# A change to a kernel

A Trainium2 kernel in raw Bass for eight cores. Each change is traced through the code before it is run; then its result is given, and at the end why.

## The inputs

From the reference program:

~~~python
kernel_name = 'mk_seq_postln_d1_jaxref_2048_b321e4'
~~~

The reference program's inputs, by name, type and shape, before any split over the cores:

~~~text
L0_attn_hidden_states: float32 [8, 2048, 2048]
L0_attn_q_a_w: float32 [1536, 2048]
L0_attn_q_a_ln_w: float32 [1536]
L0_attn_q_b_w: float32 [3072, 1536]
L0_attn_kv_a_w: float32 [576, 2048]
L0_attn_kv_a_ln_w: float32 [512]
L0_attn_kv_b_w: float32 [4096, 512]
L0_attn_o_w: float32 [2048, 2048]
L0_ffn_gate_w: float32 [5632, 2048]
L0_ffn_up_w: float32 [5632, 2048]
L0_ffn_down_w: float32 [2048, 5632]
L0_ffn_gate_s: float32 [5632]
L0_ffn_up_s: float32 [5632]
L0_ffn_down_s: float32 [2048]
~~~

## The kernel

This version passes the check below. Parts that the changes do not touch are left out, as marked.

~~~python
import numpy as np
from contextlib import ExitStack
import concourse.bass as bass
import concourse.mybir as mybir
from concourse.bass_utils import run_bass_kernel_spmd
F32 = mybir.dt.float32
BF16 = mybir.dt.bfloat16
AX = mybir.AxisListType.X
AF = mybir.ActivationFunctionType
ALU = mybir.AluOpType
D = 2048
H = 16
NOPE, ROPE, VD = 128, 64, 128
QHD = NOPE + ROPE
QL = 1536
LAT = 512
KVA = LAT + ROPE
INTER = 5632
EPS_RMS = 1e-6
EPS_LN = 1e-5
DC = D // 128
QLC = QL // 128
LATC = LAT // 128
IC = INTER // 128
HALF = IC // 2
NEG = -1.0e30
def after(eng, sem, count):
    if count > 0:
# ... lines 29 to 334 stand in the diff
        def sb(name, shape, dt=BF16):
            return es.enter_context(nc.sbuf_tensor(name, list(shape), dt))
        def ps(name, shape):
            return es.enter_context(nc.psum_tensor(name, list(shape), F32))
        kfm = sb("kfm", [128, S])
        vtm = sb("vtm", [128, S])
        kvw = [sb(f"kvw3_{i}", [128, LAT]) for i in range(3)]
        Ebuf = [sb(f"Ebuf{i}", [128, S]) for i in range(2)]
        PTsb = [sb(f"PTsb{i}", [128, 512]) for i in range(2)]
        Dg = [sb(f"Dg{i}", [128, 128]) for i in range(2)]
        pPT = [ps("pPT0", [128, 512]), ps("pPT1", [128, 512])]
        pS = ps("pS", [128, S])
# ... lines 347 to 349 left out
        NR = len(ring)
        stage, stats, cI, cMask, kln = T["stage"], T["stats"], T["cI"], T["cMask"], T["kln_c"]
        c_fm, kpe, Q_all, OX = T["c_fm"], T["kpe_lo"], T["Q_all"], T["OX"]
        (st0, st1, kvcast, kprod, k_out, vprod, v_out, score, mx, negmax, expd, rowsum, rsum, diag, ptr, pt_out,
         pv, o_out, kpe_mv, kpe_hi) = open_sems(
            nc, es, "a3_st0 a3_st1 a3_kvcast a3_kprod a3_k_out a3_vprod a3_v_out a3_score a3_mx a3_negmax"
            " a3_expd a3_rowsum a3_rsum a3_diag a3_ptr a3_pt_out a3_pv a3_o_out a3_kpe_mv a3_kpe_hi")
        landed = [st0, st1]
# ... lines 358 to 360 left out
        def width(qc, g):
            return min(512, (qc + 1) * 128 - g * 512)
        with nc.Block(no_gpsimd_drain=True) as blk:
            @blk.sync
            def _(sp):
                for h in range(H):
                    for j, src in enumerate((io["kvbk_l"][h], io["kvbv_l"][h])):
                        n = 2 * h + j
                        after(sp, kvcast, 4 * (n - 1))
                        sp.dma_start(out=stage[n % 2][:], in_=src).then_inc(landed[n % 2], 16)
            @blk.gpsimd
            def _(gp):
                gp.wait_ge(score, 8 * G)
                gp.dma_start(out=kpe[64:128, :], in_=kpe[0:64, :]).then_inc(kpe_mv, 16)
            @blk.tensor
            def _(pe):
# ... lines 377 to 380 left out
                def keys(h):
                    w = kvw[(2 * h) % 3]
                    pe.wait_ge(kvcast, 8 * h + 4)
                    for piece in range(NP):
                        b = piece % 2
                        take_bank(b)
                        for l in range(LATC):
                            mm = pe.matmul(pPT[b][:], w[:, l * 128:(l + 1) * 128],
# ... lines 389 to 392 left out
                def values(h):
                    w = kvw[(2 * h + 1) % 3]
                    pe.wait_ge(kvcast, 8 * h + 8)
                    for t in range(TC):
                        b = t % 2
                        take_bank(b)
                        for l in range(LATC):
                            mm = pe.matmul(pPT[b][:, 0:128], c_fm[:, l * S + t * 128:l * S + (t + 1) * 128],
# ... lines 401 to 549 left out
def out_projection(nc, io, T, S):
    TC = S // 128
    with ExitStack() as es:
        def sb(name, shape, dt=BF16):
            return es.enter_context(nc.sbuf_tensor(name, list(shape), dt))
# ... lines 555 to 558 left out
        junk = sb("junk4", [128, D])
        own = [sb(f"stg_a4{i}", [128, 1024], F32) for i in range(2)]
        pOP = es.enter_context(nc.psum_tensor("pOP", [128, D], F32))
        pTR = es.enter_context(nc.psum_tensor("pTR4", [128, 512], F32))
        stage, stats, cI, OX = T["stage"], T["stats"], T["cI"], T["OX"]
# ... lines 564 to 567 left out
        landed, own_landed, x_in = [st0, st1], [own0, own1], [x_in0, x_in1]
        with nc.Block(no_gpsimd_drain=True) as blk:
            @blk.sync
            def _(sp):
                n = 0
                for d in range(0, DC, 2):
                    for c in range(0, D, 512):
                        after(sp, cast, n - 1)
                        sp.dma_start(out=stage[n % 2][:], in_=io["ow_l"][d][:, c:c + 512]).then_inc(landed[n % 2], 16)
                        n += 1
            @blk.gpsimd
            def _(gp):
                for t in range(TC):
                    after(gp, resid, t - 1)
                    gp.dma_start(out=xst[t % 2][:], in_=io["x"][t * 128:(t + 1) * 128, :]).then_inc(x_in[t % 2], 16)
            @blk.tensor
            def _(pe):
                def transposes(t):
                    pe.wait_ge(applied, t + 1)
                    for d4 in range(4):
                        after(pe, xevict, 4 * t + d4)
                        for dd in range(4):
                            c = (d4 * 4 + dd) * 128
                            mm = pe.matmul(pTR[:, dd * 128:(dd + 1) * 128], x1tm[t % 2][:, c:c + 128], cI[:],
                                           start=True, stop=True)
                        mm.then_inc(xpose, 1)
# ... lines 594 to 665 left out
def ffn(nc, io, T, S, out_hbm):
    NG = S // 512
    with ExitStack() as es:
        def sb(name, shape, dt=BF16):
            return es.enter_context(nc.sbuf_tensor(name, list(shape), dt))
        def ps(name, shape):
            return es.enter_context(nc.psum_tensor(name, list(shape), F32))
# ... lines 673 to 691 left out
        stats, OX = T["stats"], T["OX"]
# ... lines 693 to 697 left out
        HW = INTER // 2
# ... lines 699 to 717 left out
        with nc.Block(no_gpsimd_drain=True) as blk:
            @blk.sync
            def _(sp):
                sp.dma_start(out=cIf[:], in_=io["ident"]).then_inc(scales, 16)
                sp.dma_start(out=gates[:], in_=io["gates_c"]).then_inc(scales, 16)
                sp.dma_start(out=ups[:], in_=io["ups_c"]).then_inc(scales, 16)
                sp.dma_start(out=downs[:], in_=io["downs_c"]).then_inc(scales, 16)
                n = 0
                for kind, grp, i in tiles():
                    src = io["gate_l"][i] if kind == "gu" else io["down_c"][i][:, 0:HW]
                    for c, cc in (gu_cols if kind == "gu" else d_cols):
                        after(sp, act_cast, n - 2)
                        sp.dma_start(out=sst[n % 3][:, 0:cc], in_=src[:, c:c + cc]).then_inc(s_in[n % 3], 16)
                        n += 1
# ... lines 732 to 747 left out
                def transposes(grp, do):
                    k = grp * DC + do
                    pe.wait_ge(x2_ok, k + 1)
                    after(pe, x2t, k)
                    for tc in range(4):
                        mm = pe.matmul(pT2[:, tc * 128:(tc + 1) * 128], x2f[do % 2][:, tc * 128:(tc + 1) * 128],
                                       cIf[:], start=True, stop=True)
                    mm.then_inc(tr, 1)
# ... lines 756 to 788 left out
            def _(act):
# ... lines 790 to 804 left out
                for grp in range(NG):
# ... lines 806 to 817 left out
                    for tc in range(4):
# ... lines 819 to 822 left out
                        act.activation(outst[:], T["x2tm_of"](x2tm, tc), AF.Square, bias=stats[:, 11:12],
                                       accum_out=stats[:, 12:13]).then_inc(square, 1)
# ... lines 825 to 827 left out
            def _(dve):
                n = [0]
                def cast_tile(kind, grp, i):
                    if kind == "gu":
                        after(dve, up_mm, grp * IC + i - 1 if i >= 2 else grp * IC)
                        dst, cols = ubf[i % 2], gu_cols
                    else:
                        after(dve, down_mm, 2 * (grp * DC + i))
                        dst, cols = dbf[1], d_cols
# ... lines 837 to 848 left out
                for grp in range(NG):
                    c0 = grp * 512
                    for ii in range(IC):
# ... lines 852 to 856 left out
                        dve.scalar_tensor_tensor(tmid[:], pG[ii % 2][:], gates[:, ii:ii + 1], sig[:],
                                                 op0=ALU.mult, op1=ALU.mult).then_inc(mid, 1)
# ... lines 859 to 862 left out
                        dve.scalar_tensor_tensor(h_fm[:, ii * 512:(ii + 1) * 512], pU[ii % 2][:], ups[:, ii:ii + 1],
                                                 tmid[:], op0=ALU.mult, op1=ALU.mult).then_inc(hdn, 1)
# ... lines 865 to 868 left out
                    for do in range(DC):
# ... lines 870 to 874 left out
                        dve.scalar_tensor_tensor(x2f[do % 2][:], pD[do % 2][:], downs[:, do:do + 1],
                                                 OX[:, do * S + c0:do * S + c0 + 512],
                                                 op0=ALU.mult, op1=ALU.add).then_inc(x2_ok, 1)
# ... lines 878 to 880 left out
                    for tc in range(4):
# ... lines 882 to 884 left out
                        dve.reduce_sum(stats[:, 10:11], row, axis=AX).then_inc(sums, 1)
                        dve.wait_ge(sums, t + 1)
                        dve.tensor_scalar_mul(stats[:, 11:12], stats[:, 10:11], -1.0 / D).then_inc(negmean, 1)
                        dve.tensor_scalar_mul(stats[:, 14:15], stats[:, 10:11], 1.0 / D).then_inc(mean, 1)
                        dve.wait_ge(square, t + 1)
                        dve.tensor_scalar(stats[:, 13:14], stats[:, 12:13], 1.0 / D, EPS_LN,
                                          op0=ALU.mult, op1=ALU.add).then_inc(var, 1)
                        dve.wait_ge(var, t + 1)
                        dve.reciprocal(stats[:, 13:14], stats[:, 13:14]).then_inc(recip, 1)
                        dve.wait_ge(root, t + 1)
                        dve.wait_ge(mean, t + 1)
                        dve.tensor_scalar(outst[:], row, stats[:, 14:15], stats[:, 13:14],
                                          op0=ALU.subtract, op1=ALU.mult).then_inc(applied, 1)
def build_program(S=2048):
# ... lines 899 to 909 stand in the diff
    out_hbm = nc.dram_tensor("out", [S, D], F32, kind="ExternalOutput").ap()
    with ExitStack() as es:
        def sb(stack, name, shape, dt=BF16, **kw):
            return stack.enter_context(nc.sbuf_tensor(name, list(shape), dt, **kw))
# ... lines 914 to 936 stand in the diff
    return nc
def _host_prep(inputs, S=2048):
    ac = np.ascontiguousarray
    qb = inputs["L0_attn_q_b_w"]
    kvb = inputs["L0_attn_kv_b_w"]
    gate_w = inputs["L0_ffn_gate_w"]
    up_w = inputs["L0_ffn_up_w"]
# ... lines 944 to 956 stand in the diff
                     .transpose(0, 2, 1, 3).reshape(H, 128, LAT))
    d["kvbv_l"] = ac(vv.transpose(0, 2, 1).reshape(H, LATC, 128, 128)
                     .transpose(0, 2, 1, 3).reshape(H, 128, LAT))
    d["ow_l"] = ac(o_w.T.reshape(DC, 128, D))
    d["gate_l"] = ac(gate_w.reshape(IC, 128, DC, 128).transpose(0, 3, 2, 1)
                     .reshape(IC, 128, D))
    d["up_l"] = ac(up_w.reshape(IC, 128, DC, 128).transpose(0, 3, 2, 1)
                   .reshape(IC, 128, D))
    d["down_c"] = ac(down_w.reshape(DC, 128, IC, 128).transpose(0, 3, 2, 1)
# ... lines 966 to 978 left out
    r2 = np.zeros((128, 128), dtype=np.float32)
    r2[0:64, 0:64] = r64
    r2[64:128, 64:128] = r64
    d["rotT"] = ac(r2.T)
    inv_freq = (np.float32(1.0) /
                (np.float32(10000.0) **
                 (np.arange(0, ROPE, 2, dtype=np.float32) / np.float32(ROPE))))
    tpos = np.arange(S, dtype=np.float32)
    freqs = np.outer(tpos, inv_freq).astype(np.float32)
# ... lines 988 to 995 stand in the diff
        d[k] = d[k].astype(np.float32, copy=False)
    return d
def kernel(**inputs):
    x = np.asarray(inputs["L0_attn_hidden_states"])
    B, S, _ = x.shape
    shared = _host_prep(inputs, S=S)
    nc = build_program(S=S)
    in_maps = []
# ... lines 1004 to 1009 stand in the diff
                     for b in range(B)], 0)
~~~

## The check

Each version is built for the chip and then run in the instruction-level simulator with its race detector on. The run must end, and the outputs must be finite and agree with the reference within bounds. A version can fail by a data race, a semaphore race, a deadlock, NaN or inf, wrong values, a read of memory that it has not written, or a refusal by the build. The simulator fills memory that was never written with NaN and refuses most reads of bytes that still belong to an earlier tile.

## Change 1, to the kernel above

~~~diff
--- before.py
+++ after.py
@@ -29,306 +29,279 @@
         eng.wait_ge(sem, count)
 def open_sems(nc, es, names):
     return [es.enter_context(nc.semaphore(n)) for n in names.split()]
-def projections(nc, io, T, S):
-    TC = S // 128
+def latent(nc, io, T, S):
+    NP = S // 512
+    NX = 7
+    NR = 3
     with ExitStack() as es:
         def sb(name, shape, dt=BF16):
             return es.enter_context(nc.sbuf_tensor(name, list(shape), dt))
-        def ps(name, shape):
-            return es.enter_context(nc.psum_tensor(name, list(shape), F32))
-        qa_w = sb("qa_w_bf", [128, DC * QL])
-        kva_w = sb("kva_w_bf", [128, DC * KVA])
-        cos_tm = sb("cos_tm_sb", [128, TC * ROPE], F32)
-        sins_tm = sb("sins_tm_sb", [128, TC * ROPE], F32)
-        x_tm = [sb(f"x_tm_bf{i}", [128, D]) for i in range(2)]
-        x_fm = [sb(f"x0fm_t{i}", [128, D]) for i in range(2)]
-        rq_tm = sb("rq_tm", [128, QL])
-        ckv_tm = sb("ckv_tm", [128, LAT])
-        kpe_sc = sb("kpe_sc", [128, ROPE], F32)
-        kpe_r1 = sb("kpe_r1", [128, ROPE], F32)
-        kpe_r2 = sb("kpe_r2", [128, ROPE], F32)
-        kpe_bf = sb("kpe_bf", [128, ROPE])
-        junk = sb("junk", [128, D])
-        pQA = ps("pQA", [128, QL])
-        pCKV = ps("pCKV", [128, LAT])
-        pKPE = ps("pKPE", [128, 64])
-        pTR = [ps("pTR", [128, 512]), ps("pTR2", [128, 512])]
-        stage, stats, cI, cMask, scl, rql = T["stage"], T["stats"], T["cI"], T["cMask"], T["scl"], T["rql"]
-        c_fm, kpe_lo, rmsqa = T["c_fm"], T["kpe_lo"], T["rmsqa_fm"]
-        (st0, st1, cast, rope_in, xpose, xevict, proj, square, meansq, recip, root, normed,
-         kpe_ev, kpe_rot, kpe_ok, init, scl_in, scl_ok) = open_sems(nc, es, (
-            "a1_st0 a1_st1 a1_cast a1_rope_in a1_xpose a1_xevict a1_proj a1_square a1_meansq a1_recip"
-            " a1_root a1_normed a1_kpe_ev a1_kpe_rot a1_kpe_ok a1_init a1_scl_in a1_scl_ok"))
-        landed = [st0, st1]
-        pieces = [(io["ident"], cI, 0, 128), (io["mask"], cMask, 0, 128)]
-        for d in range(DC):
-            pieces += [(io["qa_wT"][d * 128:(d + 1) * 128, c:c + 512], qa_w, d * QL + c, 512)
-                       for c in range(0, QL, 512)]
-        for d in range(DC):
-            pieces += [(io["kva_wT"][d * 128:(d + 1) * 128, 0:512], kva_w, d * KVA, 512),
-                       (io["kva_wT"][d * 128:(d + 1) * 128, 512:KVA], kva_w, d * KVA + 512, 64)]
-        NW = len(pieces)
-        for t in range(TC):
-            pieces += [(io["x"][t * 128:(t + 1) * 128, c:c + 512], x_tm[t % 2], c, 512)
-                       for c in range(0, D, 512)]
-        def x_group(t, d4):
-            return 4 * t + d4 + 5 * max(t - 1, 0)
-        def epi_group(t, j):
-            return 9 * t + 8 + j if t + 1 < TC else 9 * t + 4 + j
+        Q_all, rqa, c_fm, kpe_lo, cI, cMask = T["Q_all"], T["rqa_fm"], T["c_fm"], T["kpe_lo"], T["cI"], T["cMask"]
+        qln, kln = T["qln_c"], T["kln_c"]
+        qa_w = [Q_all[:, j * D:(j + 1) * D] for j in range(QLC)]
+        kv_w = [Q_all[:, (QLC + j) * D:(QLC + j + 1) * D] for j in range(LATC)]
+        pe_w = Q_all[:, (QLC + LATC) * D:(QLC + LATC) * D + DC * ROPE]
+        x0 = (QLC + LATC) * D + DC * ROPE
+        xq = [Q_all[:, x0 + i * 2048:x0 + (i + 1) * 2048] for i in range(NX)]
+        qbw = [sb(f"qbw{i}", [128, QL]) for i in range(NR)]
+        cosf = sb("cosf", [128, S])
+        sinf = sb("sinf", [128, S])
+        cRotT = sb("cRotT", [128, 128])
+        rot32 = sb("rot32", [128, 128], F32)
+        ones = sb("ones32", [128, 128], F32)
+        rbc = sb("rbc", [128, S], F32)
+        kcos = sb("kcos", [64, 512], F32)
+        ksin = sb("ksin", [64, 512], F32)
+        kraw = sb("kraw", [128, 512], F32)
+        accC = sb("accC", [128, 512], F32)
+        accQ = sb("accQ", [128, 512], F32)
+        sq = [sb(f"sq{i}", [128, 512], F32) for i in range(2)]
+        rc = sb("rc", [128, 512], F32)
+        P = [es.enter_context(nc.psum_tensor(f"pL{b}", [128, 512], F32)) for b in range(8)]
+        pC, pK, pS, pQ = P[0:4], P[4], P[5], P[6:8]
+        t1, t2 = sq, [accC, accQ]
+        raw = [kraw[:].bitcast(BF16)[:, i * 512:(i + 1) * 512] for i in range(2)]
+        w_in = open_sems(nc, es, " ".join(f"l_w{j}" for j in range(LATC + 1 + QLC)))
+        x_in = open_sems(nc, es, " ".join(f"l_x{j}" for j in range(NX)))
+        qb_in = open_sems(nc, es, " ".join(f"l_qb{j}" for j in range(NR)))
+        (consts, casts, kc_in, init, xquad, c_mm, k_mm, q_mm, sumc_mm, rot_mm, sumq_mm, sqc, accc, sqq, accq, rqa_ok,
+         msc, rootc, rc_ok, c_out, kraw_ok, kr1, kr2, kpe_ok, msq, rootq, rbc_ok, prod, q_out, raw_ok, qrot, r1, r2,
+         r3) = open_sems(
+            nc, es, "l_consts l_casts l_kc_in l_init l_xquad l_c_mm l_k_mm l_q_mm l_sumc_mm l_rot_mm l_sumq_mm l_sqc"
+            " l_accc l_sqq l_accq l_rqa_ok l_msc l_rootc l_rc_ok l_c_out l_kraw_ok l_kr1 l_kr2 l_kpe_ok l_msq l_rootq"
+            " l_rbc_ok l_prod l_q_out l_raw_ok l_qrot l_r1 l_r2 l_r3")
+        chunks = [ch for j in range(8) for ch in (2 * j, 2 * j + 1, 16 + j)]
+        items = [(n, ch, piece) for n, ch in enumerate(chunks) for piece in range(NP)]
+        def pe_count(m):
+            return sum(1 for _, ch, _ in items[:m] if ch >= 16)
         with nc.Block(no_gpsimd_drain=True) as blk:
+            @blk.gpsimd
+            def _(gp):
+                def load_x(n):
+                    m = n - NX
+                    if m >= 0:
+                        if m % 4 == 3:
+                            gp.wait_ge(q_mm, QLC * (m // 4 + 1))
+                        else:
+                            gp.wait_ge(xquad, 3 * (m // 4) + m % 4 + 1)
+                    gp.dma_start(out=xq[n % NX], in_=io["xq"][n]).then_inc(x_in[n % NX], 16)
+                gp.dma_start(out=kv_w[0], in_=io["kva_t"][0]).then_inc(w_in[0], 16)
+                for n in range(4):
+                    load_x(n)
+                for j in range(1, LATC):
+                    gp.dma_start(out=kv_w[j], in_=io["kva_t"][j]).then_inc(w_in[j], 16)
+                gp.dma_start(out=pe_w, in_=io["kpe_t"]).then_inc(w_in[LATC], 16)
+                for j in range(QLC):
+                    gp.dma_start(out=qa_w[j], in_=io["qa_t"][j]).then_inc(w_in[LATC + 1 + j], 16)
+                for n in range(4, 7):
+                    load_x(n)
+                gp.dma_start(out=cI[:], in_=io["ident"]).then_inc(casts, 16)
+                gp.dma_start(out=cMask[:], in_=io["mask"]).then_inc(casts, 16)
+                gp.dma_start(out=cRotT[:], in_=io["rotT"]).then_inc(casts, 16)
+                gp.dma_start(out=cosf[:], in_=io["cos_fm2"]).then_inc(casts, 16)
+                gp.dma_start(out=sinf[:], in_=io["sin_fm2"]).then_inc(casts, 16)
+                for n in range(7, 4 * NP):
+                    load_x(n)
+                for n, ch in enumerate(chunks):
+                    after(gp, prod, NP * (n - NR + 1))
+                    gp.dma_start(out=qbw[n % NR][:], in_=io["qb_t"][ch]).then_inc(qb_in[n % NR], 16)
             @blk.sync
             def _(sp):
-                for n, (src, _, _, cols) in enumerate(pieces):
-                    after(sp, cast, n - 1)
-                    sp.dma_start(out=stage[n % 2][:, 0:cols], in_=src).then_inc(landed[n % 2], 16)
-                    if n == 1:
-                        sp.dma_start(out=T["qln_c"][:], in_=io["qaln_cols"]).then_inc(rope_in, 16)
-                        sp.dma_start(out=T["kln_c"][:], in_=io["kvln_cols"]).then_inc(rope_in, 16)
-                        for t in range(TC):
-                            sp.dma_start(out=cos_tm[:, t * ROPE:(t + 1) * ROPE],
-                                         in_=io["cos_tm"][t * 128:(t + 1) * 128, :]).then_inc(rope_in, 16)
-                            sp.dma_start(out=sins_tm[:, t * ROPE:(t + 1) * ROPE],
-                                         in_=io["sins_tm"][t * 128:(t + 1) * 128, :]).then_inc(rope_in, 16)
+                sp.dma_start(out=qln[:], in_=io["qaln_cols"]).then_inc(consts, 16)
+                sp.dma_start(out=kln[:], in_=io["kvln_cols"]).then_inc(consts, 16)
+                sp.dma_start(out=rot32[:], in_=io["rotT"]).then_inc(consts, 16)
+                for t in range(NP):
+                    after(sp, kpe_ok, t)
+                    sp.dma_start(out=kcos[:], in_=io["cos_fm2"][0:64, t * 512:(t + 1) * 512]).then_inc(kc_in, 16)
+                    sp.dma_start(out=ksin[:], in_=io["sin_fm2"][0:64, t * 512:(t + 1) * 512]).then_inc(kc_in, 16)
             @blk.tensor
             def _(pe):
-                def transposes(group, src, cols, rows=128):
-                    after(pe, xevict, group - 1)
-                    for k, c in enumerate(cols):
-                        mm = pe.matmul(pTR[group % 2][0:rows, k * 128:(k + 1) * 128],
-                                       src[:, c:c + rows], cI[:], start=True, stop=True)
-                    mm.then_inc(xpose, 1)
-                def epilogue(t):
-                    pe.wait_ge(normed, 2 * t + 2)
-                    for j in range(3):
-                        transposes(epi_group(t, j), rq_tm, [j * 512 + k * 128 for k in range(4)])
-                    transposes(epi_group(t, 3), ckv_tm, [k * 128 for k in range(4)])
-                    pe.wait_ge(kpe_ok, t + 1)
-                    transposes(epi_group(t, 4), kpe_bf, [0], 64)
-                for t in range(TC):
-                    pe.wait_ge(cast, NW + 4 * (t + 1))
-                    for d4 in range(4):
-                        transposes(x_group(t, d4), x_tm[t % 2], [d4 * 512 + k * 128 for k in range(4)])
-                    if t > 0:
-                        epilogue(t - 1)
-                    pe.wait_ge(xevict, x_group(t, 3) + 1)
-                    if t > 0:
-                        pe.wait_ge(kpe_ev, t)
+                def group(t, ps, w, width, done, last=False):
                     for d in range(DC):
-                        st, sp = d == 0, d == DC - 1
-                        xd = x_fm[t % 2][:, d * 128:(d + 1) * 128]
-                        for j in range(3):
-                            pe.matmul(pQA[:, j * 512:(j + 1) * 512], xd,
-                                      qa_w[:, d * QL + j * 512:d * QL + (j + 1) * 512], start=st, stop=sp)
-                        pe.matmul(pCKV[:], xd, kva_w[:, d * KVA:d * KVA + LAT], start=st, stop=sp)
-                        mm = pe.matmul(pKPE[:], xd, kva_w[:, d * KVA + LAT:(d + 1) * KVA], start=st, stop=sp)
-                    mm.then_inc(proj, 1)
-                epilogue(TC - 1)
+                        n = 4 * t + d // 4
+                        if d % 4 == 0:
+                            pe.wait_ge(x_in[n % NX], 16 * (n // NX + 1))
+                        mm = pe.matmul(ps, w[:, d * width:(d + 1) * width], xq[n % NX][:, (d % 4) * 512:(d % 4 + 1) * 512],
+                                       start=(d == 0), stop=(d == DC - 1))
+                        if last and d % 4 == 3 and d < DC - 1:
+                            mm.then_inc(xquad, 1)
+                    mm.then_inc(done, 1)
+                def sum_q(t):
+                    pe.wait_ge(accq, (QLC - 1) * (t + 1))
+                    pe.wait_ge(kr2, t + 1)
+                    pe.matmul(pS[:], ones[:], accQ[:], start=True, stop=True).then_inc(sumq_mm, 1)
+                pe.wait_ge(init, 3)
+                for t in range(NP):
+                    for j in range(LATC):
+                        pe.wait_ge(w_in[j], 16)
+                        after(pe, c_out, LATC * (t - 1) + j + 1)
+                        group(t, pC[j][:], kv_w[j], 128, c_mm)
+                        if t > 0 and j == 0:
+                            sum_q(t - 1)
+                    pe.wait_ge(w_in[LATC], 16)
+                    after(pe, kraw_ok, t)
+                    after(pe, kr1, t)
+                    group(t, pK[0:64, :], pe_w, ROPE, k_mm)
+                    for j in range(QLC):
+                        m = t * QLC + j
+                        pe.wait_ge(w_in[LATC + 1 + j], 16)
+                        after(pe, rqa_ok, m - 1)
+                        after(pe, sqq, m - 1)
+                        group(t, pQ[m % 2][:], qa_w[j], 128, q_mm, last=(j == QLC - 1))
+                        if j == 0:
+                            pe.wait_ge(accc, (LATC - 1) * (t + 1))
+                            after(pe, msq, t)
+                            pe.matmul(pS[:], ones[:], accC[:], start=True, stop=True).then_inc(sumc_mm, 1)
+                        if j == 1:
+                            pe.wait_ge(consts, 48)
+                            pe.wait_ge(kraw_ok, t + 1)
+                            pe.wait_ge(msc, t + 1)
+                            pe.matmul(pS[:], rot32[:], kraw[:], start=True, stop=True).then_inc(rot_mm, 1)
+                def rot(r):
+                    pe.wait_ge(raw_ok, r + 1)
+                    after(pe, r2, r)
+                    pe.matmul(pK[:], cRotT[:], raw[r % 2], start=True, stop=True).then_inc(qrot, 1)
+                pe.wait_ge(casts, 80)
+                pe.wait_ge(c_out, LATC * NP)
+                pe.wait_ge(kr1, NP)
+                for m, (n, ch, piece) in enumerate(items):
+                    if piece == 0:
+                        pe.wait_ge(qb_in[n % NR], 16 * (n // NR + 1))
+                    if m >= 4:
+                        pe.wait_ge(q_out, m - 3)
+                        after(pe, raw_ok, pe_count(m - 3))
+                    for k in range(QLC):
+                        mm = pe.matmul(pC[m % 4][:], qbw[n % NR][:, k * 128:(k + 1) * 128],
+                                       rqa[:, k * S + piece * 512:k * S + (piece + 1) * 512],
+                                       start=(k == 0), stop=(k == QLC - 1))
+                    mm.then_inc(prod, 1)
+                    if m == 0:
+                        sum_q(NP - 1)
+                    if m > 0 and items[m - 1][1] >= 16:
+                        rot(pe_count(m - 1))
+                rot(pe_count(len(items) - 1))
             @blk.scalar
             def _(act):
-                act.wait_ge(scl_in, 2)
-                act.activation(scl[:], scl[:], AF.Sqrt).then_inc(scl_ok, 1)
-                for t in range(TC):
-                    act.wait_ge(proj, t + 1)
-                    after(act, normed, 2 * t)
-                    act.activation(junk[:, 0:QL], pQA[:], AF.Square, accum_out=stats[:, 0:1]).then_inc(square, 1)
-                    act.activation(junk[:, QL:QL + LAT], pCKV[:], AF.Square,
-                                   accum_out=stats[:, 3:4]).then_inc(square, 1)
-                    act.wait_ge(recip, 2 * t + 2)
-                    act.activation(stats[:, 2:3], stats[:, 1:2], AF.Sqrt).then_inc(root, 1)
-                    act.activation(stats[:, 5:6], stats[:, 4:5], AF.Sqrt).then_inc(root, 1)
-                    act.wait_ge(root, 2 * t + 2)
-                    if t > 0:
-                        act.wait_ge(xpose, epi_group(t - 1, 4) + 1)
-                    act.activation(rq_tm[:], pQA[:], AF.Copy, scale=stats[:, 2:3]).then_inc(normed, 1)
-                    act.activation(ckv_tm[:], pCKV[:], AF.Copy, scale=stats[:, 5:6]).then_inc(normed, 1)
+                for t in range(NP):
+                    for j in range(LATC):
+                        act.wait_ge(c_mm, LATC * t + j + 1)
+                        if j == 0:
+                            after(act, sumc_mm, t)
+                            dst = accC
+                        else:
+                            dst = sq[j % 2]
+                            if j <= 2:
+                                after(act, accq, (QLC - 1) * t)
+                            else:
+                                act.wait_ge(accc, (LATC - 1) * t + j - 2)
+                        act.activation(dst[:], pC[j][:], AF.Square).then_inc(sqc, 1)
+                    act.wait_ge(k_mm, t + 1)
+                    after(act, rot_mm, t)
+                    act.activation(kraw[0:64, :], pK[0:64, :], AF.Copy).then_inc(kraw_ok, 1)
+                    for j in range(QLC):
+                        m = QLC * t + j
+                        if j == 1:
+                            act.wait_ge(msc, t + 1)
+                            act.activation(rc[:], rc[:], AF.Sqrt).then_inc(rootc, 1)
+                        act.wait_ge(q_mm, m + 1)
+                        if j == 0:
+                            after(act, sumq_mm, t)
+                            dst = accQ
+                        else:
+                            dst = sq[j % 2]
+                            if j <= 2:
+                                act.wait_ge(accc, (LATC - 1) * (t + 1))
+                            else:
+                                act.wait_ge(accq, (QLC - 1) * t + j - 2)
+                        act.activation(dst[:], pQ[m % 2][:], AF.Square).then_inc(sqq, 1)
+                    act.wait_ge(msq, t + 1)
+                    act.activation(rbc[:, t * 512:(t + 1) * 512], rbc[:, t * 512:(t + 1) * 512],
+                                   AF.Sqrt).then_inc(rootq, 1)
+                for m, (n, ch, piece) in enumerate(items):
+                    if ch >= 16:
+                        r = pe_count(m)
+                        act.wait_ge(prod, m + 1)
+                        after(act, qrot, r - 1)
+                        act.activation(raw[r % 2], pC[m % 4][:], AF.Copy).then_inc(raw_ok, 1)
             @blk.vector
             def _(dve):
-                def cast_piece(n):
-                    src, dst, col, cols = pieces[n]
-                    dve.wait_ge(landed[n % 2], 16 * (n // 2 + 1))
-                    dve.tensor_copy(dst[:, col:col + cols], stage[n % 2][:, 0:cols]).then_inc(cast, 1)
-                def epilogue(t):
-                    dve.wait_ge(square, 2 * t + 1)
-                    dve.tensor_scalar(stats[:, 1:2], stats[:, 0:1], rql[:], EPS_RMS,
-                                      op0=ALU.mult, op1=ALU.add).then_inc(meansq, 1)
-                    dve.wait_ge(square, 2 * t + 2)
-                    dve.tensor_scalar(stats[:, 4:5], stats[:, 3:4], 1.0 / LAT, EPS_RMS,
-                                      op0=ALU.mult, op1=ALU.add).then_inc(meansq, 1)
-                    dve.wait_ge(meansq, 2 * t + 2)
-                    dve.reciprocal(stats[:, 1:2], stats[:, 1:2]).then_inc(recip, 1)
-                    dve.reciprocal(stats[:, 4:5], stats[:, 4:5]).then_inc(recip, 1)
-                    if t > 0:
-                        dve.wait_ge(kpe_ok, t)
-                    dve.tensor_copy(kpe_sc[:], pKPE[:]).then_inc(kpe_ev, 1)
-                    dve.wait_ge(kpe_ev, t + 1)
-                    dve.tensor_mul(kpe_r1[:], kpe_sc[:], cos_tm[:, t * ROPE:(t + 1) * ROPE]).then_inc(kpe_rot, 1)
-                    swapped = bass.AP(kpe_sc, 32, [[ROPE, 128], [-32, 2], [1, 32]])
-                    dve.tensor_tensor(
-                        kpe_r2[:].rearrange("p (a b) -> p a b", a=2), swapped,
-                        sins_tm[:, t * ROPE:(t + 1) * ROPE].rearrange("p (a b) -> p a b", a=2),
-                        ALU.mult).then_inc(kpe_rot, 1)
-                    dve.wait_ge(kpe_rot, 2 * t + 2)
-                    if t > 0:
-                        dve.wait_ge(xpose, epi_group(t - 1, 4) + 1)
-                    dve.tensor_add(kpe_bf[:], kpe_r1[:], kpe_r2[:]).then_inc(kpe_ok, 1)
-                    for j in range(3):
-                        g = epi_group(t, j)
-                        dve.wait_ge(xpose, g + 1)
-                        dve.tensor_copy(
-                            bass.AP(rmsqa, j * 4 * S + t * 128, [[QLC * S, 128], [S, 4], [1, 128]]),
-                            pTR[g % 2][:].rearrange("p (a b) -> p a b", a=4)).then_inc(xevict, 1)
-                    g = epi_group(t, 3)
-                    dve.wait_ge(xpose, g + 1)
-                    dve.tensor_copy(
-                        bass.AP(c_fm, t * 128, [[LATC * S, 128], [S, 4], [1, 128]]),
-                        pTR[g % 2][:].rearrange("p (a b) -> p a b", a=4)).then_inc(xevict, 1)
-                    g = epi_group(t, 4)
-                    dve.wait_ge(xpose, g + 1)
-                    dve.tensor_copy(kpe_lo[0:64, t * 128:(t + 1) * 128],
-                                    pTR[g % 2][0:64, 0:128]).then_inc(xevict, 1)
-                cast_piece(0)
-                cast_piece(1)
-                dve.memset(scl[:], float(QHD)).then_inc(init, 1)
-                dve.memset(rql[:], float(QL)).then_inc(init, 1)
+                dve.memset(ones[:], 1.0).then_inc(init, 1)
+                dve.memset(kraw[64:128, :], 0.0).then_inc(init, 1)
                 dve.memset(kpe_lo[64:128, :], 0.0).then_inc(init, 1)
-                dve.wait_ge(init, 3)
-                dve.reciprocal(scl[:], scl[:]).then_inc(scl_in, 1)
-                dve.reciprocal(rql[:], rql[:]).then_inc(scl_in, 1)
-                dve.wait_ge(scl_in, 2)
-                dve.wait_ge(scl_ok, 1)
-                for n in range(2, NW + 4):
-                    cast_piece(n)
-                dve.wait_ge(rope_in, 16 * (2 + 2 * TC))
-                for t in range(TC):
-                    if t > 1:
-                        dve.wait_ge(proj, t - 1)
-                    for d4 in range(4):
-                        g = x_group(t, d4)
-                        dve.wait_ge(xpose, g + 1)
-                        dve.tensor_copy(x_fm[t % 2][:, d4 * 512:(d4 + 1) * 512],
-                                        pTR[g % 2][:]).then_inc(xevict, 1)
-                    if t + 1 < TC:
-                        for c in range(4):
-                            cast_piece(NW + 4 * (t + 1) + c)
-                    if t > 0:
-                        epilogue(t - 1)
-                dve.wait_ge(proj, TC)
-                epilogue(TC - 1)
-def queries(nc, io, T, S):
-    NP = S // 512
-    with ExitStack() as es:
-        def sb(name, shape, dt=BF16):
-            return es.enter_context(nc.sbuf_tensor(name, list(shape), dt))
-        qbw = sb("qbw_bf", [128, 18 * 512])
-        cRotT = sb("cRotT", [128, 128])
-        cosf = sb("cosf", [128, S])
-        sinf = sb("sinf", [128, S])
-        pe_raw = sb("pe_raw", [128, 512])
-        t1 = sb("t1", [128, 512], F32)
-        t2 = sb("t2", [128, 512], F32)
-        t3 = sb("t3", [128, 512], F32)
-        own = [sb(f"stg_a2{i}", [128, 512], F32) for i in range(2)]
-        pW = [es.enter_context(nc.psum_tensor(f"pW{i}", [128, 512], F32)) for i in range(2)]
-        pROT = es.enter_context(nc.psum_tensor("pROT", [128, 512], F32))
-        stage, qln, scl, rmsqa, Q_all = T["stage"], T["qln_c"], T["scl"], T["rmsqa_fm"], T["Q_all"]
-        (st0, st1, cast, own0, own1, own_cast, prod, q_out, raw_ok, rot, rot1, rot2, rot3) = open_sems(
-            nc, es, "a2_st0 a2_st1 a2_cast a2_own0 a2_own1 a2_own_cast a2_prod a2_q_out a2_raw_ok"
-            " a2_rot a2_rot1 a2_rot2 a2_rot3")
-        landed, own_landed = [st0, st1], [own0, own1]
-        consts = [(io["cos_fm2"][:, c:c + 512], cosf, c, 512) for c in range(0, S, 512)]
-        consts += [(io["sin_fm2"][:, c:c + 512], sinf, c, 512) for c in range(0, S, 512)]
-        consts += [(io["rotT"], cRotT, 0, 128)]
-        NCST = len(consts)
-        PER = 4 * NP
-        def weights(g, k):
-            return io["qbn_g"][g, k] if g < 4 else io["qbp_g"][g - 4, k]
-        def slot(g, k):
-            return (g * QLC + k) % 18
-        def slot_free(eng, g, k):
-            n = g * QLC + k - 18
-            if n >= 0:
-                eng.wait_ge(prod, PER * (n // QLC + 1))
-        with nc.Block(no_gpsimd_drain=True) as blk:
-            @blk.sync
-            def _(sp):
-                n = 0
-                for src, _, _, cols in consts:
-                    after(sp, cast, n - 1)
-                    sp.dma_start(out=stage[n % 2][:, 0:cols], in_=src).then_inc(landed[n % 2], 16)
-                    n += 1
-                for g in range(6):
-                    for k in range(0, QLC, 2):
-                        after(sp, cast, n - 1)
-                        sp.dma_start(out=stage[n % 2][:], in_=weights(g, k)).then_inc(landed[n % 2], 16)
-                        n += 1
-            @blk.scalar
-            def _(act):
-                m = 0
-                for g in range(6):
-                    for k in range(1, QLC, 2):
-                        after(act, own_cast, m - 1)
-                        act.dma_start(out=own[m % 2][:], in_=weights(g, k)).then_inc(own_landed[m % 2], 16)
-                        slot_free(act, g, k)
-                        act.wait_ge(own_landed[m % 2], 16 * (m // 2 + 1))
-                        act.activation(qbw[:, slot(g, k) * 512:(slot(g, k) + 1) * 512], own[m % 2][:],
-                                       AF.Copy, scale=qln[:, k:k + 1]).then_inc(own_cast, 1)
-                        m += 1
-            @blk.tensor
-            def _(pe):
-                for g in range(6):
-                    pe.wait_ge(cast, NCST + 6 * (g + 1))
-                    pe.wait_ge(own_cast, 6 * (g + 1))
-                    for i in range(PER):
-                        cc, piece, n = i // NP, i % NP, g * PER + i
-                        after(pe, q_out, n - 1)
-                        for k in range(QLC):
-                            s = slot(g, k)
-                            mm = pe.matmul(pW[n % 2][:], qbw[:, s * 512 + cc * 128:s * 512 + (cc + 1) * 128],
-                                           rmsqa[:, k * S + piece * 512:k * S + (piece + 1) * 512],
-                                           start=(k == 0), stop=(k == QLC - 1))
-                        mm.then_inc(prod, 1)
-                        if g >= 4:
-                            r = (g - 4) * PER + i
-                            pe.wait_ge(raw_ok, r + 1)
-                            after(pe, rot2, r)
-                            pe.matmul(pROT[:], cRotT[:], pe_raw[:], start=True, stop=True).then_inc(rot, 1)
-            @blk.vector
-            def _(dve):
-                n = 0
-                for _, dst, col, cols in consts:
-                    dve.wait_ge(landed[n % 2], 16 * (n // 2 + 1))
-                    dve.tensor_copy(dst[:, col:col + cols], stage[n % 2][:, 0:cols]).then_inc(cast, 1)
-                    n += 1
-                for g in range(6):
-                    for k in range(0, QLC, 2):
-                        slot_free(dve, g, k)
-                        dve.wait_ge(landed[n % 2], 16 * (n // 2 + 1))
-                        dve.tensor_scalar_mul(qbw[:, slot(g, k) * 512:(slot(g, k) + 1) * 512],
-                                              stage[n % 2][:], qln[:, k:k + 1]).then_inc(cast, 1)
-                        n += 1
-                    for i in range(PER):
-                        cc, piece, m = i // NP, i % NP, g * PER + i
-                        ch = 4 * g + cc
-                        dst = Q_all[:, ch * S + piece * 512:ch * S + (piece + 1) * 512]
-                        dve.wait_ge(prod, m + 1)
-                        if g < 4:
-                            dve.tensor_scalar_mul(dst, pW[m % 2][:], scl[:]).then_inc(q_out, 1)
-                            continue
-                        r = (g - 4) * PER + i
-                        after(dve, rot, r)
-                        dve.tensor_copy(pe_raw[:], pW[m % 2][:]).then_inc(raw_ok, 1)
-                        dve.wait_ge(cast, NCST)
-                        after(dve, rot3, 2 * r)
-                        dve.tensor_mul(t1[:], pW[m % 2][:],
-                                       cosf[:, piece * 512:(piece + 1) * 512]).then_inc(q_out, 1)
-                        dve.wait_ge(rot, r + 1)
-                        dve.tensor_mul(t2[:], pROT[:],
-                                       sinf[:, piece * 512:(piece + 1) * 512]).then_inc(rot2, 1)
-                        dve.wait_ge(rot2, r + 1)
-                        dve.wait_ge(q_out, m + 1)
-                        dve.tensor_add(t3[:], t1[:], t2[:]).then_inc(rot3, 1)
-                        dve.wait_ge(rot3, 2 * r + 1)
-                        dve.tensor_scalar_mul(dst, t3[:], scl[:]).then_inc(rot3, 1)
+                dve.wait_ge(consts, 48)
+                def norm_q(t):
+                    piece = rbc[:, t * 512:(t + 1) * 512]
+                    dve.wait_ge(sumq_mm, t + 1)
+                    dve.tensor_scalar(piece, pS[:], QHD / QL, EPS_RMS * QHD,
+                                      op0=ALU.mult, op1=ALU.add).then_inc(msq, 1)
+                    dve.wait_ge(rootq, t + 1)
+                    dve.reciprocal(piece, piece).then_inc(rbc_ok, 1)
+                for t in range(NP):
+                    tok = slice(t * 512, (t + 1) * 512)
+                    for j in range(LATC):
+                        if t > 0 and j == 0:
+                            norm_q(t - 1)
+                        dve.wait_ge(sqc, LATC * t + j + 1)
+                        if j > 0:
+                            after(dve, accc, (LATC - 1) * t + j - 1)
+                            dve.tensor_add(accC[:], accC[:], sq[j % 2][:]).then_inc(accc, 1)
+                    dve.wait_ge(kc_in, 32 * (t + 1))
+                    dve.wait_ge(kraw_ok, t + 1)
+                    for j in range(QLC):
+                        m = QLC * t + j
+                        if j == 1:
+                            dve.wait_ge(sumc_mm, t + 1)
+                            after(dve, c_out, LATC * t)
+                            dve.tensor_scalar(rc[:], pS[:], 1.0 / LAT, EPS_RMS,
+                                              op0=ALU.mult, op1=ALU.add).then_inc(msc, 1)
+                            dve.wait_ge(rootc, t + 1)
+                            dve.reciprocal(rc[:], rc[:]).then_inc(rc_ok, 1)
+                            dve.wait_ge(rc_ok, t + 1)
+                            for l in range(LATC):
+                                dve.scalar_tensor_tensor(c_fm[:, l * S + t * 512:l * S + (t + 1) * 512], pC[l][:],
+                                                         kln[:, l:l + 1], rc[:], op0=ALU.mult,
+                                                         op1=ALU.mult).then_inc(c_out, 1)
+                        dve.wait_ge(q_mm, m + 1)
+                        dve.tensor_scalar_mul(rqa[:, j * S + t * 512:j * S + (t + 1) * 512], pQ[m % 2][:],
+                                              qln[:, j:j + 1]).then_inc(rqa_ok, 1)
+                        dve.wait_ge(sqq, m + 1)
+                        if j > 0:
+                            after(dve, accq, (QLC - 1) * t + j - 1)
+                            dve.tensor_add(accQ[:], accQ[:], sq[j % 2][:]).then_inc(accq, 1)
+                        if j == 3:
+                            dve.wait_ge(rot_mm, t + 1)
+                            dve.tensor_mul(kcos[:], pK[0:64, :], kcos[:]).then_inc(kr1, 1)
+                            dve.tensor_mul(ksin[:], pS[0:64, :], ksin[:]).then_inc(kr2, 1)
+                            dve.wait_ge(kr1, t + 1)
+                            dve.wait_ge(kr2, t + 1)
+                            dve.tensor_add(kpe_lo[0:64, tok], kcos[:], ksin[:]).then_inc(kpe_ok, 1)
+                def finish_rope(m):
+                    _, ch, piece = items[m]
+                    r = pe_count(m)
+                    tok = slice(piece * 512, (piece + 1) * 512)
+                    dve.wait_ge(qrot, r + 1)
+                    dve.tensor_mul(t2[r % 2][:], pK[:], sinf[:, tok]).then_inc(r2, 1)
+                    dve.wait_ge(r2, r + 1)
+                    dve.tensor_add(t2[r % 2][:], t2[r % 2][:], t1[r % 2][:]).then_inc(r3, 1)
+                    dve.wait_ge(r3, r + 1)
+                    dve.tensor_mul(Q_all[:, ch * S + piece * 512:ch * S + (piece + 1) * 512], t2[r % 2][:], rbc[:, tok])
+                dve.wait_ge(casts, 80)
+                for m, (n, ch, piece) in enumerate(items):
+                    tok = slice(piece * 512, (piece + 1) * 512)
+                    if m == 0:
+                        norm_q(NP - 1)
+                        dve.wait_ge(rbc_ok, NP)
+                    dve.wait_ge(prod, m + 1)
+                    if ch < 16:
+                        dve.tensor_mul(Q_all[:, ch * S + piece * 512:ch * S + (piece + 1) * 512], pC[m % 4][:],
+                                       rbc[:, tok]).then_inc(q_out, 1)
+                    else:
+                        dve.tensor_mul(t1[pe_count(m) % 2][:], pC[m % 4][:], cosf[:, tok]).then_inc(q_out, 1)
+                    if m > 0 and items[m - 1][1] >= 16:
+                        dve.wait_ge(q_out, m)
+                        finish_rope(m - 1)
+                dve.wait_ge(q_out, len(items))
+                finish_rope(len(items) - 1)
 def attention(nc, io, T, S):
     TC, NP = S // 128, S // 512
     with ExitStack() as es:
@@ -899,11 +872,12 @@
     assert S % 512 == 0
     nc = bass.Bass("TRN2", target_bir_lowering=False)
     shapes = {
-        "x": [S, D], "qa_wT": [D, QL], "kva_wT": [D, KVA], "qbn_g": [4, QLC, 128, 512],
-        "qbp_g": [2, QLC, 128, 512], "kvbk_l": [H, 128, LAT], "kvbv_l": [H, 128, LAT], "ow_l": [DC, 128, D],
+        "x": [S, D], "xq": [S // 128, 128, D], "qa_t": [QLC, 128, D], "kva_t": [LATC, 128, D],
+        "kpe_t": [128, DC * ROPE], "qb_t": [24, 128, QL],
+        "kvbk_l": [H, 128, LAT], "kvbv_l": [H, 128, LAT], "ow_l": [DC, 128, D],
         "gate_l": [IC, 128, D], "up_l": [IC, 128, D], "down_c": [DC, 128, INTER], "qaln_cols": [128, QLC],
         "kvln_cols": [128, LATC], "gates_c": [128, IC], "ups_c": [128, IC], "downs_c": [128, DC],
-        "ident": [128, 128], "mask": [128, 128], "rotT": [128, 128], "cos_tm": [S, ROPE], "sins_tm": [S, ROPE],
+        "ident": [128, 128], "mask": [128, 128], "rotT": [128, 128],
         "cos_fm2": [128, S], "sin_fm2": [128, S],
     }
     io = {k: nc.dram_tensor(k, s, F32, kind="ExternalInput").ap() for k, s in shapes.items()}
@@ -914,23 +888,21 @@
         T = {"x2tm_of": lambda x2tm, tc: x2tm[:, tc * D:(tc + 1) * D]}
         T["cI"] = sb(es, "cI", [128, 128])
         T["cMask"] = sb(es, "cMask", [128, 128])
-        T["stage"] = [sb(es, f"stage{i}", [128, 512], F32) for i in range(2)]
         T["stats"] = sb(es, "stats", [128, 22], F32)
         T["qln_c"] = sb(es, "qln_c", [128, QLC], F32)
         T["kln_c"] = sb(es, "kln_c", [128, LATC], F32)
-        T["scl"] = sb(es, "scl", [128, 1], F32)
-        T["rql"] = sb(es, "rql", [128, 1], F32)
         right = ExitStack()
         with ExitStack() as phA:
             T["c_fm"] = sb(phA, "c_fm", [128, LATC * S])
             T["kpe_lo"] = sb(phA, "kpe_lo", [128, S])
-            T["rmsqa_fm"] = sb(right, "rmsqa_fm", [128, QLC * S], side="right")
-            projections(nc, io, T, S)
             T["Q_all"] = sb(phA, "Q_all", [128, 24 * S])
-            queries(nc, io, T, S)
+            T["rqa_fm"] = sb(right, "rqa_fm", [128, QLC * S], side="right")
+            latent(nc, io, T, S)
             right.close()
+            T["stage"] = [sb(phA, f"stage{i}", [128, 512], F32) for i in range(2)]
             T["OX"] = sb(right, "OX", [128, DC * S], side="right")
             attention(nc, io, T, S)
+        T["stage"] = [sb(es, f"stage_o{i}", [128, 512], F32) for i in range(2)]
         out_projection(nc, io, T, S)
         ffn(nc, io, T, S, out_hbm)
         right.close()
@@ -944,13 +916,13 @@
     down_w = inputs["L0_ffn_down_w"]
     o_w = inputs["L0_attn_o_w"]
     d = {}
-    d["qa_wT"] = ac(inputs["L0_attn_q_a_w"].T)
-    d["kva_wT"] = ac(inputs["L0_attn_kv_a_w"].T)
-    nope_rows = np.concatenate([qb[h * QHD:h * QHD + NOPE] for h in range(H)], 0)
-    pe_order = [h for p in range(H // 2) for h in (p, p + H // 2)]
-    pe_rows = np.concatenate([qb[h * QHD + NOPE:(h + 1) * QHD] for h in pe_order], 0)
-    d["qbn_g"] = ac(nope_rows.T.reshape(QLC, 128, 4, 512).transpose(2, 0, 1, 3))
-    d["qbp_g"] = ac(pe_rows.T.reshape(QLC, 128, 2, 512).transpose(2, 0, 1, 3))
+    d["qa_t"] = ac(inputs["L0_attn_q_a_w"].reshape(QLC, 128, DC, 128).transpose(0, 3, 2, 1).reshape(QLC, 128, D))
+    kva = inputs["L0_attn_kv_a_w"]
+    d["kva_t"] = ac(kva[:LAT].reshape(LATC, 128, DC, 128).transpose(0, 3, 2, 1).reshape(LATC, 128, D))
+    d["kpe_t"] = ac(kva[LAT:].reshape(ROPE, DC, 128).transpose(2, 1, 0).reshape(128, DC * ROPE))
+    nope = [qb[h * QHD:h * QHD + NOPE] for h in range(H)]
+    rope = [np.concatenate([qb[h * QHD + NOPE:(h + 1) * QHD] for h in (p, p + H // 2)], 0) for p in range(H // 2)]
+    d["qb_t"] = ac(np.stack(nope + rope).reshape(24, 128, QLC, 128).transpose(0, 3, 2, 1).reshape(24, 128, QL))
     kk = np.stack([kvb[h * 256:h * 256 + 128] for h in range(H)], 0)
     vv = np.stack([kvb[h * 256 + 128:(h + 1) * 256] for h in range(H)], 0)
     d["kvbk_l"] = ac(kk.transpose(0, 2, 1).reshape(H, LATC, 128, 128)
@@ -988,8 +960,6 @@
     emb = np.concatenate([freqs, freqs], -1)
     cos_t = np.cos(emb, dtype=np.float32)
     sin_t = np.sin(emb, dtype=np.float32)
-    d["cos_tm"] = ac(cos_t)
-    d["sins_tm"] = ac(np.concatenate([-sin_t[:, :32], sin_t[:, 32:]], 1))
     d["cos_fm2"] = ac(np.vstack([cos_t.T, cos_t.T]))
     d["sin_fm2"] = ac(np.vstack([sin_t.T, sin_t.T]))
     for k in d:
@@ -1004,6 +974,8 @@
     for b in range(B):
         m = dict(shared)
         m["x"] = np.ascontiguousarray(x[b])
+        m["xq"] = np.ascontiguousarray(x[b].reshape(S // 512, 512, 4, 4, 128).transpose(0, 2, 4, 3, 1)
+                                       .reshape(S // 128, 128, D))
         in_maps.append(m)
     res = run_bass_kernel_spmd(nc, in_maps, core_ids=list(range(B)))
     return np.stack([np.asarray(res.results[b]["out"], dtype=np.float32)
~~~

### Trace

1. The hunks, in order.
- `projections` and `queries` become one `latent`. The weights `qa_w`, `kv_w`, `pe_w` and the x tiles live inside `Q_all`. PSUM is eight banks, `pC` 0-3, `pK` 4, `pS` 5, `pQ` 6-7. There are 61 semaphores. `sq`, `accC`, `accQ` and `kraw` are reused as `t1`, `t2` and `raw`.
- `shapes`: `xq`, `qa_t`, `kva_t`, `kpe_t`, `qb_t` come in; the old layouts and `cos_tm`, `sins_tm` go.
- `build_program`: `scl`, `rql` go; `Q_all` precedes `latent`; `stage` is allocated after it, and again as `stage_o`.
- `_host_prep` and `kernel`: the matching host layouts.

2. SBUF space, S=2048, bytes per partition. Constants: 256+256+88+48+16 = 664. `c_fm` 16384, `kpe_lo` 4096, `Q_all` 98304, `rqa` 49152 make 167936. Local: `qbw` 9216, `cosf`+`sinf` 8192, `cRotT` 256, `rot32`+`ones` 1024, `rbc` 8192, six 2048-byte tiles 12288, `sq` 4096, together 43264. The total is 211864, against about 208 KiB, so about 1,000 bytes remain. Rounding three small tiles to 32 bytes adds 40. It fits. PSUM uses exactly eight 2 KiB banks.

3. `Q_all` layout. `qa_w` ends at column 24576, `kv_w` at 32768, `pe_w` at 33792, and seven x slots at 48128, below 49152. Phase 2 writes `Q_all` only after a `prod`, which the PE posts after all projection matmuls. The Trainium skill's TensorE page says matmuls complete in program order, so those reads are over.

4. Do the host layouts match? `xq` becomes (t, quad, p, dd, tok), and `n = 4 * t + d // 4` with columns `(d % 4) * 512` reads that. `qa_t` and `kva_t` are (j, p, d, o), `kpe_t` is (p, d, o), `qb_t` is (ch, p, k, o); the matmul slices agree. Rope chunk 16+p still holds heads p and p+8. The casting loads are on `gp`; the `sp` loads are F32 to F32.

5. x slots. Load 7 goes to slot 0 with m=0 and waits `xquad` 1, posted at d=3 of the last q group of t=0. Load 10 has m=3 and waits `q_mm` 12. Load 15 has m=8 and waits `xquad` 7. The PE waits `x_in` at 16, 32, 48 for successive uses of a slot. `qbw` slot n%3 is reloaded after `prod` NP*(n-2), the end of chunk n-3. Each reload follows consumption of the previous increment, so no wait mixes two loads. `casts` 80 and `consts` 48 are whole totals; `kc_in` pairs are gated by `kpe_ok`.

6. The c accumulation. At t=0 ACT writes `accC` for j=0 and `sq[1]`, `sq[0]` for j=1,2; j=3 waits `accc` 1 before reusing `sq[1]`. DVE adds wait `sqc` and the preceding `accc`. PE waits `accc` 3 before the ones-matmul. At t=1, `accC` waits `sumc_mm` 1 and `sq` waits `accq` 11. For q, j=3 waits `accq` 11t+1, the add of j=1, which used the same slot. These close.

7. `pS` and `pK`. `sumc` into `pS` waits `msq` t, `rot32` waits `msc`, and `sum_q` waits `kr2`; each is the last reader of the former contents. `pK` is rewritten after `kraw_ok` and `kr1`. `kraw[64:128]` is zeroed and covered by `init` 3. Phase 2 writes `pK` after `kr1` NP, which lies behind `rot_mm` and so behind `kraw_ok`.

8. Can the loop hang? ACT ends trip t waiting `msq` t+1. DVE gives it in `norm_q(t)` at the start of trip t+1, needing `sumq_mm`, which PE posts after its first c group of t+1. That group needs `c_out` 4t+1 and x tiles, neither behind ACT's wait. On the last trip PE posts it after item 0, while DVE and ACT wait for nothing later. No cycle appears.

9. Is `rqa` complete for the PE? The loop only reaches `rqa_ok` 46 of 48. Items 0-2 read pieces 0-2. Item 3 reads piece 3, after `sum_q(3)` waited `accq` 44. That add follows the last `rqa` write on DVE, a strict FIFO by the skill. The suspicion closes at `pe.wait_ge(accq, ...)`.

10. Phase 2, first rope chunk: items 8-11, r=0..3. Item 12 waits `q_out` 9 and `raw_ok` 1, so bank 0 has been read by DVE and ACT. `raw[0]` for r=2 waits `qrot` 1. `finish_rope(8)` runs at item 9 after `q_out` 9, so `t1[0]` is written. `t2[0]` is reused at r=2; its r=0 reader carries no increment, but DVE has since waited `r3` 2, from a later instruction. The last item 95 ends with `rot(31)` and `finish_rope(95)`.

11. Arithmetic. `rbc` is sqrt(QHD*(mean+eps)) inverted, so both norm and score scale are applied; QHD/QL = 0.125 is right. `rc` uses 1/LAT. The `ones` matmul gives the sum on every partition. Values agree.

12. Which engines read one PSUM bank together? In the q loop ACT does `act.wait_ge(q_mm, m + 1)` and then Square of `pQ[m % 2][:]`. DVE does `dve.wait_ge(q_mm, m + 1)` and then `tensor_scalar_mul(rqa[...], pQ[m % 2][:]`. DVE waits `sqq` m+1 only after its own read, and ACT's read has no wait on `rqa_ok` m+1. At m=0 both start from the same increment, `q_mm` 1: bank 6, all partitions, two engines, no order. ACT may be late or early, but nothing forbids overlap. `rqa_ok` and `sqq` hold back the PE, not the two readers from each other.

13. The same shape in phase 2: at item 8, `act.wait_ge(prod, m + 1)` then Copy from `pC[0]`, and `dve.wait_ge(prod, m + 1)` then `tensor_mul(t1[...], pC[m % 4][:]`. Again one bank, two readers, one increment. The removed code had DVE do both reads of `pW`. The c groups differ: DVE's `c_out` follows `sqc` for all four banks, and `pK` is read by DVE after `kraw_ok`.

14. Does read against read count? Bytes are not changed, so a detector of conflicting writes alone would stay silent. The Trainium skill's PSUM page says a ScalarE read with a VectorE read on one bank and quadrant raises the collision error, with wrong data for the readers.

15. Attention and the rest: `stage` exists under its name before `attention` and again before `out_projection`. `scl`, `rql` and `rmsqa_fm` appear in no printed later line. `cI`, `cMask` loads are covered by `casts` 80. The left-out lines of attention are not judged.

16. Weighing. Space, slots, counts, layout and arithmetic close. The one fault met is the unordered pair of reads of `pQ` at m=0, repeated for every q group, and of `pC` for each rope item. It is first met in trip t=0. The forecast is a PSUM bank conflict, with real doubt over whether the detector treats two reads as one; otherwise the version would pass.

Verdict before the run: it fails with a data race (chance of passing: 48 in 100).

### Result

The version failed with a data race.

~~~text
PsumBankConflict: PSUM bank conflict (core 0): DVE READ(pL6) and the earlier Activation READ(pL6) both use PSUM bank 6, partitions 0-31, and nothing orders them: the earlier instruction is Activation instruction #6 and engine DVE is only synchronized with Activation instructions through #5.
Prior Instruction I-3198 : ACT Activation out=[dt.float32@accQ_set:[[512, 128], [1, 512]]] in=[dt.float32@pL6_set:[[512, 128], [1, 512]], 0, 1, 0] func=ActivationFunctionType.Square  update:S[l_sqq]++1
Current Instruction I-3513 : DVE TensorScalarPtr out=[dt.bfloat16@rqa_fm_set:[[24576, 128], [1, 512]]] in=[dt.float32@pL6_set:[[512, 128], [1, 512]], dt.float32@qln_c_set:[[12, 128], [1, 1]]] op0=AluOpType.mult reverse0=False op1=AluOpType.bypass reverse1=False apply_transpose=False is_tensor_scalar_addr=False is_scalar_tensor_tensor=False is_tensor_tensor_scan=False negate_second_output=False  update:S[l_rqa_ok]++1
~~~

## Trying a fix

Step 12 found this fault: DVE's `tensor_scalar_mul` and ACT's Square read pL6, which is `pQ[0]`, with ACT known only through #5. Step 13 names its twin in `pC`. A repair must cover both pairs. DVE can take ACT's existing counts, `sqq` and `raw_ok`, before reading.

~~~diff
--- before.py
+++ after.py
@@ -263,7 +263,7 @@
                                                          op1=ALU.mult).then_inc(c_out, 1)
                         dve.wait_ge(q_mm, m + 1)
+                        dve.wait_ge(sqq, m + 1)
                         dve.tensor_scalar_mul(rqa[:, j * S + t * 512:j * S + (t + 1) * 512], pQ[m % 2][:],
                                               qln[:, j:j + 1]).then_inc(rqa_ok, 1)
-                        dve.wait_ge(sqq, m + 1)
                         if j > 0:
                             after(dve, accq, (QLC - 1) * t + j - 1)
@@ -297,4 +297,5 @@
                                        rbc[:, tok]).then_inc(q_out, 1)
                     else:
+                        dve.wait_ge(raw_ok, pe_count(m) + 1)
                         dve.tensor_mul(t1[pe_count(m) % 2][:], pC[m % 4][:], cosf[:, tok]).then_inc(q_out, 1)
                     if m > 0 and items[m - 1][1] >= 16:
~~~

Each DVE read now follows the ACT read of the same bank. The new risk is a cycle. ACT's Square waits only for earlier adds, `msc` or `sumq_mm` t, all issued ahead of the moved wait. ACT's Copy for rope r waits `qrot` r-1, which PE posts using `r2` r-2 from earlier DVE work. No cycle or space is added; a fault hidden in the left-out attention lines remains possible. Chance of passing: 85 in 100.

The patched version passed the check.

The run confirms that the patched version passes; it was not run on a chip. The patch cures the fault and gives up the overlap of the two engines' reads of one bank. The `raw_ok` hunk was not tested alone. The forecast's "waits only for earlier adds, `msc` or `sumq_mm` t" is false: ACT also does `act.wait_ge(q_mm, m + 1)`. The PE posts that after `rqa_ok` and `sqq` m-1, so no cycle follows.

## Why change 1 failed

The Trainium skill's PSUM page gives the rule: a ScalarE read against a VectorE read on one bank and quadrant raises `PSUM_COLLISION` and mostly returns wrong data. Before the change ACT alone read `pQA` and `pCKV`, and DVE alone read `pW`. On a chip the harm comes when the reads overlap; no run on one is shown.

The trace in hindsight. The forecast was right. Step 12 decided it and holds. The result settles the doubt of steps 14 and 16: the detector does count two reads as a conflict. Step 13's second pair was not reported because the run stopped first; the patched version orders it with the `raw_ok` wait. Step 15 left the unprinted attention lines unjudged; the patched version passed with them in place.

To carry over. When a change lets ScalarE and VectorE both read one PSUM bank in the same 32-partition quadrant, check that one engine waits for the other's read; a shared wait on the matmul does not order them, though neither writes the bank.
